# A change to a kernel

A Trainium2 kernel in Tile for eight cores. Each change is traced through the code before it is run; then its result is given, and at the end why.

## The inputs

From the reference program:

~~~python
kernel_name = 'mk_prb_d2_jaxref_r8_cb4391'
~~~

The reference program's inputs, by name, type and shape, before any split over the cores:

~~~text
L0_attn_x: bfloat16 [2, 1024, 128]
L0_attn_ln_w: bfloat16 [128]
L0_attn_ln_b: bfloat16 [128]
L0_attn_qkv_w: bfloat16 [384, 128]
L0_attn_qkv_b: bfloat16 [384]
L0_attn_out_w: bfloat16 [128, 128]
L0_attn_out_b: bfloat16 [128]
L0_ffn_gate_w: bfloat16 [128, 64]
L0_ffn_gate_b: bfloat16 [64]
L0_ffn_w1: bfloat16 [64, 128, 512]
L0_ffn_b1: bfloat16 [64, 512]
L0_ffn_w2: bfloat16 [64, 512, 128]
L0_ffn_b2: bfloat16 [64, 128]
L1_attn_W_rvk: bfloat16 [384, 128]
L1_attn_W_out: bfloat16 [128, 128]
L1_attn_time_decay: bfloat16 [128]
L1_attn_time_first: bfloat16 [128]
L1_ffn_Wg: bfloat16 [128, 8]
L1_ffn_W1: bfloat16 [8, 128, 256]
L1_ffn_b1: bfloat16 [8, 256]
L1_ffn_W2: bfloat16 [8, 256, 128]
L1_ffn_b2: bfloat16 [8, 128]
~~~

## The kernel

This version passes the check below. Parts that the changes do not touch are left out, as marked.

~~~python
import numpy as np
import ml_dtypes
import concourse.bass as bass
from concourse import mybir
F32 = mybir.dt.float32
BF = mybir.dt.bfloat16
I32 = mybir.dt.int32
AF = mybir.ActivationFunctionType
OP = mybir.AluOpType
AX = mybir.AxisListType
GROUPS = [list(range(8))]
LN2 = 0.6931471805599453
def input_shard_spec():
    e8 = ("core_a", "core_b", "hbm")
    return {
        "L0_ffn_w1": (e8, None, None),
        "L0_ffn_b1": (e8, None),
        "L0_ffn_w2": (e8, None, None),
        "L0_ffn_b2": (e8, None),
    }
def _consts():
    r = np.arange(128)
    ident = np.eye(128)
    us = (r[:, None] < r[None, :]).astype(np.float32)
    ones = np.ones((128, 128))
# ... lines 26 to 57 left out
def kernel(tc, ins, outs):
# ... lines 59 to 61 left out
    V, S, G, T = nc.vector, nc.scalar, nc.gpsimd, nc.tensor
    cb_np, cf_np, c8_np, ct_np, io_np, wt_np = _consts()
    d_cb = nc.inline_tensor(cb_np, "k_cb")
    scr = nc.dram_tensor("k_scr", [128, 2048], BF)
# ... lines 66 to 70 left out
    with tc.sbuf_pool(name="sb", bufs=1) as sb, \
# ... lines 72 to 76 left out
        def st(shape, dt, name):
            return sb.tile(shape, dt, name=name)
        def ps1(shape=(128, 512), dt=F32):
            return pM.tile(list(shape), dt, name="m", tag="m")
        cols = [0.0]
        def MM(o, lhsT, rhs, **kw):
            n = 1
            for d in rhs.shape[1:]:
                n *= d
            cols[0] += n * lhsT.shape[0] / 128.0
            T.matmul(o, lhsT=lhsT, rhs=rhs, **kw)
        def ps2():
            return pS.tile([128, 1024], F32, name="S", tag="S")
# ... lines 90 to 155 left out
        ident = cb[:, 0:128]
        blk8 = cb[:, 128:256]
        us = cb[:, 256:384]
        ones = cb[:, 384:512]
# ... lines 160 to 168 left out
        def keep(o):
            MM(o[:, 0:256], lhsT=zw[:, 0:1].to_broadcast([128, 128]), rhs=ident[:, 0:1].to_broadcast([128, 256]), start=False, stop=False, skip_group_check=True)
        v32 = st([128, 8, 16, 32], BF, "v32")
        V.memset(v32[:], 0.0)
        V.memset(v32[:, :, :, 8:9], 1.0)
        def warm(n):
            t = ps1()
            for _ in range(n):
                T.matmul(t[:], lhsT=zw[:, 0:1].to_broadcast([128, 128]), rhs=zw[:, 0:1].to_broadcast([128, 512]), start=True, stop=True, skip_group_check=True)
        def stats(x_ap, n, name):
# ... lines 179 to 190 left out
            return mean, v
        def rstd(v, n, name, scale=1.0 / 128, eps=0):
            t = st([128, n], F32, name + "l")
            r = st([128, n], F32, name + "r")
            S.activation(t[:], v[:], AF.Ln, bias=epsc[:, eps:eps + 1], scale=scale)
            S.activation(r[:], t[:], AF.Exp, scale=-0.5)
            return r
        man = tc.manual_schedule(engines={mybir.EngineType.PE, mybir.EngineType.Activation, mybir.EngineType.DVE})
        man.__enter__()
        warm(5)
        pw = ps1([128, 1024], BF)
        for a in range(3):
            T.transpose(pw[:, a * 128:(a + 1) * 128], qw[:, a, :], ident)
        wqT = st([128, 3, 128], BF, "wqT")
        S.copy(wqT[:].rearrange("p a b -> p (a b)"), pw[:, 0:384])
        lnwf = st([128, 2], F32, "lnwf")
        V.tensor_copy(lnwf[:], lnw[:])
        slot = list(range(8)) + list(range(10, 18))
# ... lines 209 to 216 left out
        def bn10(lo, hi):
            for i in range(lo, hi):
                V.bn_stats(s6a[:, i, :], xs[:, (i + 8) % 10, :])
        def stats10(lo, hi):
            z = slice(lo, hi)
            V.tensor_tensor(ad[:, z], s6a[:, z, 1], s6a[:, z, 4], op=OP.subtract)
            V.tensor_tensor(av[:, z], s6a[:, z, 2], s6a[:, z, 5], op=OP.add)
            V.scalar_tensor_tensor(ad[:, z], ad[:, z], 32.0, ad[:, z], op0=OP.mult, op1=OP.mult)
            V.tensor_tensor(av[:, z], av[:, z], ad[:, z], op=OP.add)
            V.tensor_tensor(am[:, z], s6a[:, z, 1], s6a[:, z, 4], op=OP.add)
            V.tensor_scalar(am[:, z], am[:, z], 0.5, None, op0=OP.mult)
        def rs10(lo, hi):
            z = slice(lo, hi)
            S.activation(al[:, z], av[:, z], AF.Ln, bias=epsc[:, 1:2], scale=(1 + 1e-5) / 128)
            S.activation(ar[:, z], al[:, z], AF.Exp, scale=-0.5)
        s6b = st([128, 8, 6], F32, "s6b")
        sm2 = st([128, 8], F32, "sm2")
        sv2 = st([128, 8], F32, "sv2")
        sd2 = st([128, 8], F32, "sd2")
        rl = st([128, 8], F32, "rl")
        r1b = st([128, 8], F32, "r1b")
        def bn8(lo, hi):
            for i in range(lo, hi):
                V.bn_stats(s6b[:, i, :], xs[:, 10 + i, :])
        def stats8():
            V.tensor_tensor(sd2[:], s6b[:, :, 1], s6b[:, :, 4], op=OP.subtract)
            V.tensor_tensor(sv2[:], s6b[:, :, 2], s6b[:, :, 5], op=OP.add)
            V.scalar_tensor_tensor(sd2[:], sd2[:], 32.0, sd2[:], op0=OP.mult, op1=OP.mult)
            V.tensor_tensor(sv2[:], sv2[:], sd2[:], op=OP.add)
            V.tensor_tensor(sm2[:], s6b[:, :, 1], s6b[:, :, 4], op=OP.add)
            V.tensor_scalar(sm2[:], sm2[:], 0.5, None, op0=OP.mult)
        xn2 = st([128, 10, 128], BF, "xn2")
        hT = st([128, 1280], BF, "hT")
        def h_t(lo, n, act):
            pt = pO.tile([128, 1024], BF, name="hq", tag="O") if n == 2 and lo >= 6 else ps1([128, 1024], BF)
            for i in range(n):
                T.transpose(pt[:, i * 128:(i + 1) * 128], xn2[:, lo + i, :], ident)
            if act:
                S.activation(hT[:, lo * 128:(lo + n) * 128], pt[:, 0:n * 128], AF.Identity, bias=lnwf[:, 1:2], scale=lnwf[:, 0:1])
            else:
                V.tensor_scalar(hT[:, lo * 128:(lo + n) * 128], pt[:, 0:n * 128], lnwf[:, 0:1], lnwf[:, 1:2], op0=OP.mult, op1=OP.add)
        def qk_bias(w, n, two):
            if two:
                t = ps2()
                u, ss = t[:, 0:n], t[:, 512:512 + n]
            elif n == 256:
                t = ps1()
                u, ss = t[:, 0:n], t[:, 256:256 + n]
            else:
                u, ss = ps1()[:], ps1()[:]
            T.matmul(u, lhsT=qbr[:, w * 128:(w + 1) * 128], rhs=ones[:, 0:1].to_broadcast([128, n]), start=True, stop=False)
            return u, ss
        def qk_norm(dst, w, src, n, name, uss):
            u, ss = uss
            T.matmul(u, lhsT=wqT[:, w, :], rhs=src, start=False, stop=True)
            yield
            sq = st([128, n], BF, name + "sq")
            S.activation(sq[:], u, AF.Square)
            yield
            T.matmul(ss, lhsT=blk8, rhs=sq[:], start=True, stop=True)
            lg = st([128, n], F32, name + "lg")
            S.activation(lg[:], ss, AF.Ln, scale=65536.0)
            rn = st([128, n], F32, name + "rn")
            S.activation(rn[:], lg[:], AF.Exp, scale=-0.5, bias=epsc[:, 2:3])
            V.scalar_tensor_tensor(dst, rn[:], 1e12, u, op0=OP.min, op1=OP.mult)
            yield
        qT = st([128, 256], BF, "qT")
        kT = st([128, 1024], BF, "kT")
# ... lines 285 to 288 left out
        def logits(i0):
            pl = lps[i0] = ps1()
            for i in range(4):
                MM(pl[:, i * 72:(i + 1) * 72], lhsT=xT[:, i0 + i, :], rhs=gch[:], start=True, stop=False)
                MM(pl[:, i * 72:(i + 1) * 72], lhsT=xT[:, i0 + i, :], rhs=gcl[:], start=False, stop=True)
        def lgraw(i0):
            S.copy(lgt[:, i0:i0 + 4, :].rearrange("p i e -> p (i e)"), lps[i0][:, 0:288])
        def r_all():
            S.activation(al[:], av[:], AF.Ln, bias=epsc[:, 0:1], scale=1.0 / 128)
            S.activation(r1[:], al[:], AF.Exp, scale=-0.5)
        def x_mm(k):
            pt = ps1([128, 1024], BF)
            for i in range(8):
                T.transpose(pt[:, i * 128:(i + 1) * 128], xs[:, slot[8 * k + i], :], ident)
            return pt
        def x_cp(pt, k, q, n):
            S.copy(xT[:, 8 * k + q:8 * k + q + n, :].rearrange("p a b -> p (a b)"), pt[:, q * 128:(q + n) * 128])
        def v_proj(k):
            pv = ps1()
            for i in range(4):
                T.matmul(pv[:, i * 128:(i + 1) * 128], lhsT=hT[:, (4 * k + i) * 128:(4 * k + i + 1) * 128], rhs=wqT[:, 2, :], start=True, stop=True)
            V.tensor_copy(v32[:, 4 * k:4 * k + 4, :, 0:8], pv[:].rearrange("p (i h d) -> p i h d", i=4, d=8))
        fz = [pO.tile([128, 512], F32, name="fz", tag="O")]
        def fill(n):
            for _ in range(n):
                T.matmul(fz[0][:, 0:128], lhsT=zw[:, 0:1].to_broadcast([128, 128]), rhs=zw[:, 0:1].to_broadcast([128, 128]), start=True, stop=True, skip_group_check=True)
# ... lines 315 to 321 left out
        bk = qk_bias(1, 256, True)
        pg = ps1()
        T.matmul(pg[:, 0:72], lhsT=ones, rhs=gw[:], start=True, stop=True)
        gc = st([128, 72], F32, "gc")
        gch = st([128, 72], BF, "gch")
        gcl = st([128, 72], BF, "gcl")
        def xn2_v(p):
            i = (p + 8) % 10
            V.tensor_scalar(xn2[:, i, :], xs[:, i, :], am[:, p:p + 1], ar[:, p:p + 1], op0=OP.subtract, op1=OP.mult)
        V.scalar_tensor_tensor(gc[:], pg[:, 0:72], -1.0 / 128, gw[:], op0=OP.mult, op1=OP.add)
        V.tensor_copy(gch[:], gc[:])
        V.tensor_tensor(gcl[:], gc[:], gch[:], op=OP.subtract)
        bn10(4, 6)
        for p in range(4):
            xn2_v(p)
        p1 = x_mm(1)
        x_cp(p1, 1, 0, 4)
        fill(3)
        logits(0)
        fill(2)
        h_t(8, 2, True)
        bn10(6, 8)
        h_t(0, 2, False)
        lgraw(0)
        x_cp(p1, 1, 4, 4)
        fz[0] = pO.tile([128, 512], F32, name="fz", tag="O")
        fill(2)
        gq = qk_norm(qT[:], 0, hT[:, 1024:1280], 256, "q", bq)
        gk = qk_norm(kT[:, 0:256], 1, hT[:, 0:256], 256, "k0", bk)
        next(gq)
        next(gk)
        next(gq)
        next(gk)
        bn10(8, 10)
        stats10(4, 10)
        logits(4)
        logits(8)
        fill(3)
        bn8(0, 2)
        rs10(4, 10)
        lgraw(4)
        for p in range(4, 8):
            xn2_v(p)
        next(gq)
        for v in range(4):
            V.tensor_scalar(qm[:, :, v, :], qT[:].rearrange("p (h t) -> p h t", h=2), cf[:, 12 + v:13 + v], 0.0, op0=OP.mult, op1=OP.add)
        for v in range(4, 8):
            G.tensor_scalar(qm[:, :, v, :], qT[:].rearrange("p (h t) -> p h t", h=2), cf[:, 12 + v:13 + v], 0.0, op0=OP.mult, op1=OP.add)
        next(gk)
        h_t(2, 4, False)
        kb = qk_bias(1, 512, False)
        lgraw(8)
        r_all()
        bn8(2, 4)
        fill(4)
        def second_keys():
            g = qk_norm(kT[:, 256:768], 1, hT[:, 256:768], 512, "k1", kb)
            next(g)
            for p in (8, 9):
                xn2_v(p)
            h_t(6, 2, False)
            v_proj(0)
            bn8(4, 8)
            yield
            next(g)
            v_proj(1)
            stats8()
            logits(12)
            yield
            next(g)
            lgraw(12)
            route_a()
            yield
            S.activation(rl[:], sv2[:], AF.Ln, bias=epsc[:, 0:1], scale=1.0 / 128)
            S.activation(r1b[:], rl[:], AF.Exp, scale=-0.5)
            g = qk_norm(kT[:, 768:1024], 1, hT[:, 768:1024], 256, "k2", qk_bias(1, 256, False))
            next(g)
            next(g)
            route_b()
            yield
            next(steps)
            next(g)
            for i in range(16):
                G.tensor_scalar(xn[:, i, :], xs[:, slot[i], :], sr[:, i:i + 1], nmr[:, i:i + 1], op0=OP.mult, op1=OP.add)
            S.activation(wd[:], tdf[:, 0:1], AF.Exp)
            G.tensor_scalar(wd[:], wd[:], -1.0, 0.0, op0=OP.mult, op1=OP.add)
            G.tensor_copy(uf[:], tdf[:, 1:2])
            yield
        sr = st([128, 16], F32, "sr")
        nmr = st([128, 16], F32, "nmr")
        xn = st([128, 16, 128], BF, "xn")
        gbf = st([128, 72], F32, "gbf")
        wT = st([128, 5, 128], BF, "wT")
        owT, roT = wT[:, 0, :], wT[:, 4, :]
        obF = st([128, 128], F32, "obF")
        base = st([128, 2, 128], F32, "base")
        wd = st([128, 1], F32, "wd")
        uf = st([128, 1], F32, "uf")
        tw = st([128, 256], F32, "tw")
        wB = st([128, 256], F32, "wB")
        def scale_max(E, i0, r_):
            E.tensor_tensor(lgt[:, i0:i0 + 8, :], lgt[:, i0:i0 + 8, :], r_.unsqueeze(2).to_broadcast([128, 8, 72]), op=OP.mult)
            E.tensor_tensor(lgt[:, i0:i0 + 8, :], lgt[:, i0:i0 + 8, :], gbf[:].unsqueeze(1).to_broadcast([128, 8, 72]), op=OP.add)
            for i in range(i0, i0 + 8):
                V.max(t8[:, i, :], lgt[:, i, 0:64])
        def route_a():
            G.tensor_copy(gbf[:], gbb[:])
            G.tensor_copy(sr[:, 0:8], r1[:, 2:10])
            scale_max(G, 0, sr[:, 0:8])
        def route_b():
            G.tensor_copy(sr[:, 8:16], r1b[:])
            scale_max(V, 8, r1b[:])
            G.tensor_tensor(nmr[:, 0:8], am[:, 2:10], r1[:, 2:10], op=OP.mult)
            G.tensor_tensor(nmr[:, 8:16], sm2[:], r1b[:], op=OP.mult)
            for z in (slice(0, 8), slice(8, 16)):
                G.tensor_scalar(nmr[:, z], nmr[:, z], -1.0, 0.0, op0=OP.mult, op1=OP.add)
            G.memset(b1[:], 0.0)
            nc.sync.dma_start(out=b1[0:8, :], in_=ins["L0_ffn_b1"][:, :])
            G.memset(b2[:], 0.0)
            nc.sync.dma_start(out=b2[0:8, :], in_=ins["L0_ffn_b2"][:, :])
# ... lines 442 to 445 left out
        def consts2():
            pw2 = ps1([128, 1024], BF)
            T.transpose(pw2[:, 0:128], ow[:], ident)
            for a in range(3):
                T.transpose(pw2[:, (1 + a) * 128:(2 + a) * 128], rw[:, a, :], ident)
            T.transpose(pw2[:, 512:640], row[:], ident)
            V.tensor_copy(wT[:].rearrange("p a b -> p (a b)"), pw2[:, 0:640])
            yield
            po = ps1()
            T.matmul(po[:, 0:128], lhsT=qb[:, 0:1].to_broadcast([128, 128]), rhs=owT, start=True, stop=True)
            V.tensor_tensor(obF[:], po[:, 0:128], obb[:], op=OP.add)
            for h in range(2):
                V.tensor_scalar(base[:, h, :], xs[:, 8 + h, :], am[:, h:h + 1], r1[:, h:h + 1], op0=OP.subtract, op1=OP.mult)
            V.tensor_tensor(base[:], base[:], xs[:, 8:10, :], op=OP.add)
            V.tensor_tensor(base[:], base[:], obF[:].unsqueeze(1).to_broadcast([128, 2, 128]), op=OP.add)
            V.tensor_scalar(tw[:], cf[:, 20:276], wd[:, 0:1], None, op0=OP.mult)
            V.tensor_scalar(wB[:], cf[:, 20:276], 0.0, wd[:, 0:1], op0=OP.mult, op1=OP.add)
        rcv = st([128, 8, 256], BF, "rcv")
        def moe():
            mk = st([128, 16, 8], BF, "mk")
            V.tensor_tensor(mk[:], lgt[:, :, 64:72], t8[:, :, 2:3].to_broadcast([128, 16, 8]), op=OP.is_ge)
            eg = st([128, 16, 11], F32, "eg")
            G.tensor_tensor(eg[:, :, 0:8], lgt[:, :, 64:72], t8[:, :, 0:1].to_broadcast([128, 16, 8]), op=OP.subtract)
            G.tensor_tensor(eg[:, :, 8:11], t8[:, :, 0:3], t8[:, :, 0:1].to_broadcast([128, 16, 3]), op=OP.subtract)
            yield 0
            mkp = mk[:].rearrange("p (k j) e -> p k j e", j=2)
            pt_ = ps1()
            MM(pt_[:, 0:128], lhsT=mk[:].rearrange("p i e -> p (i e)"), rhs=ones, start=True, stop=True)
            totB = st([128, 128], BF, "totB")
            V.tensor_copy(totB[:], pt_[:, 0:128])
            pp = ps1()
            pp4 = pp[:, 0:128].rearrange("p (k j e) -> p k j e", j=2, e=8)
            for j in range(2):
                MM(pp4, lhsT=us, rhs=mkp[:, :, j:j + 1, :].to_broadcast([128, 8, 2, 8]), start=(j == 0), stop=False, skip_group_check=True)
            MM(pp4[:, :, 1, :], lhsT=ident, rhs=mkp[:, :, 0, :], start=False, stop=False, skip_group_check=True)
            yield 0
            MM(pp[:, 0:128], lhsT=totB[:], rhs=wt[:], start=False, stop=True, skip_group_check=True)
            posm = st([128, 2, 8, 8], BF, "posm")
            for j in range(2):
# ... lines 485 to 488 left out
            P = st([128, 2, 8, 64, 8], BF, "P")
            it3 = iota_c[:].rearrange("p (c e) -> p c e", e=8)
            def pbuild(eng, j, k0, n):
                eng.tensor_tensor(P[:, j, k0:k0 + n, :, :], posm[:, j, k0:k0 + n, :].unsqueeze(2).to_broadcast([128, n, 64, 8]),
                                  it3.unsqueeze(1).to_broadcast([128, n, 64, 8]), op=OP.is_equal)
            pbuild(V, 0, 0, 2)
            pbuild(V, 1, 0, 2)
            ppt = ps1([128, 1024], BF)
            for j in range(2):
                T.transpose(ppt[0:64, j * 128:(j + 1) * 128], posx[:, j, :, :].rearrange("p e k -> p (e k)"), ident)
            posT = st([64, 128, 2], BF, "posT")
            V.tensor_copy(posT[:].rearrange("q p j -> q j p"), ppt[0:64, 0:256].rearrange("q (j p) -> q j p", j=2))
            nc.sync.dma_start(out=scr[:, :].rearrange("(c e) (k t) -> (e k) c t", e=8, k=8),
                              in_=posT[:].rearrange("q p j -> q (p j)").unsqueeze(1).to_broadcast([64, 16, 256]))
            PB = st([128, 8, 256], BF, "PB")
            for hb in range(2):
                src0 = bat * 4 if hb == 0 else (1 - bat) * 4
                nc.sync.dma_start(out=PB[:, 4 * hb:4 * hb + 4, :].rearrange("p k t -> p (k t)"), in_=scr[:, bass.ds(src0 * 256, 1024)])
            for k0, n in ((2, 3), (5, 3)):
                for j in range(2):
                    pbuild(V, j, k0, n)
            yield 0
            c2 = consts2()
            pb = ps1()
            order = [(k, j) for k in range(8) for j in range(2)]
            for i, (k, j) in enumerate(order):
                MM(pb[:], lhsT=xn[:, 2 * k + j, :], rhs=P[:, j, k, :, :].rearrange("p c e -> p (c e)"), start=(i == 0), stop=(i == 15))
                if i == 7:
                    S.activation(eg[:], eg[:], AF.Exp)
                    gd = st([128, 16], F32, "gd")
                    V.tensor_reduce(gd[:], eg[:, :, 8:11], axis=AX.X, op=OP.add)
# ... lines 520 to 524 left out
                if i in (9, 11, 13):
                    next(c2, None)
                if i % 2 == 1:
                    yield 0
            bufT = st([128, 64, 8], BF, "bufT")
            V.tensor_copy(bufT[:].rearrange("p c e -> p (c e)"), pb[:])
            PT = st([128, 4, 2048], BF, "PT")
            for s in range(4):
                V.tensor_scalar(PT[:, s, :], PB[:].rearrange("p k t -> p (k t)"), cf[:, s:s + 1], None, op0=OP.is_equal)
            yield 0
            hTs = st([128, 4, 64, 8], BF, "hTs")
            phs = []
            def ffn1(ht):
                ph = ps1()
                MM(ph[:], lhsT=b1[:, ht::4], rhs=ind_e, start=True, stop=False, skip_group_check=True)
                for e in range(8):
                    MM(ph[:, e::8], lhsT=w1[:, e, ht::4], rhs=bufT[:, :, e], start=False, stop=(e == 7), skip_group_check=True)
                phs.append(ph)
            def gelu(ht):
                S.activation(hTs[:, ht, :, :].rearrange("p c e -> p (c e)"), phs[ht][:], AF.Gelu)
            for ht in range(3):
                ffn1(ht)
                yield 0
            for ht in range(3):
                gelu(ht)
            pgs = ps2()
            for s in range(4):
                for i, (k, j) in enumerate(order):
                    MM(pgs[:, s * 8:(s + 1) * 8], lhsT=P[:, j, k, s * 16:(s + 1) * 16, :].rearrange("p c e -> p (c e)"),
                             rhs=gt[:, 2 * k + j, :], start=(i == 0), stop=(i == 15))
            gsm = st([128, 4, 8], F32, "gsm")
# ... lines 556 to 561 left out
            for _ in range(2):
                keep(obuf[max(obuf)])
            py = ps1()
            MM(py[:], lhsT=b2[:], rhs=ind_e, start=True, stop=False, skip_group_check=True)
            for ht in range(4):
                for e in range(8):
                    MM(py[:, e::8], lhsT=w2[:, e, ht, :], rhs=hTs[:, ht, :, e], start=False, stop=(e == 7 and ht == 3), skip_group_check=True)
            yT = st([128, 512], BF, "yT")
            V.tensor_copy(yT[:], py[:])
            yield 0
            pyt = ps1([128, 1024], BF)
            for s in range(4):
                T.transpose(pyt[:, s * 128:(s + 1) * 128], yT[:, s * 128:(s + 1) * 128], ident)
            y = st([128, 4, 128], BF, "y")
            for s in range(4):
                V.tensor_scalar(y[:, s, :], pyt[:, s * 128:(s + 1) * 128], gsl[:, s:s + 1], None, op0=OP.mult)
            yield 0
            snd = st([128, 8, 256], BF, "snd")
            for k in range(4):
                pc = ps1()
                for i in range(4):
                    ti = 4 * k + i
                    for s in range(4):
                        MM(pc[:, i * 128:(i + 1) * 128], lhsT=PT[:, s, (ti // 2) * 256 + ti % 2:(ti // 2) * 256 + 256:2],
                                 rhs=y[:, s, :], start=(s == 0), stop=(s == 3))
                    if i % 2 == 1:
                        yield 0
                V.tensor_copy(snd[:, 2 * k:2 * k + 2, :].rearrange("p c f -> p (c f)"), pc[:])
            with tc.collective(replica_groups=GROUPS, shared_outs=[rcv[:]], sems=1) as cc:
                (sem,) = cc.sems
                n = cc.remote_dma_broadcast_einops(rcv[:], snd[:], remote_sem=sem, rearrange="R p S f -> S p R f")
                cc.wait_inc(sem, n, acquire=[rcv[:]])
        Pf = st([128, 257], F32, "Pf")
        Af = st([128, 257], F32, "Af")
        Bf = st([128, 257], F32, "Bf")
        G.memset(Pf[:, 0:1], -1.0e38)
        G.memset(Af[:, 0:1], 0.0)
        G.memset(Bf[:, 0:1], 0.0)
        M0 = st([128, 256], F32, "M0")
        N0 = st([128, 256], F32, "N0")
        D0 = st([128, 256], F32, "D0")
        SG = st([128, 256], F32, "SG")
        MR = st([128, 256], F32, "MR")
        x1m = st([128, 2, 128], F32, "x1m")
        xb = st([128, 2, 128], F32, "xb")
        def finish_attention(half):
            oh = wk.tile([128, 512], BF, name="oh")
            ol = wk.tile([128, 512], BF, name="ol")
            if half == 0:
                of = st([128, 512], F32, "of")
                S.copy(of[:], obuf[0][:])
                yield
                G.tensor_copy(oh[:], of[:])
                G.tensor_tensor(ol[:], of[:], oh[:], op=OP.subtract)
            else:
                V.tensor_copy(oh[:], obuf[1][:])
                V.tensor_tensor(ol[:], obuf[1][:], oh[:], op=OP.subtract)
            yield
            pq = ps1()
            for g in range(4):
                MM(pq[:, g * 128:(g + 1) * 128], lhsT=oh[:, g * 128:(g + 1) * 128], rhs=ident, start=True, stop=False)
                MM(pq[:, g * 128:(g + 1) * 128], lhsT=ol[:, g * 128:(g + 1) * 128], rhs=ident, start=False, stop=True)
            O3 = pq[:].rearrange("p (h d) -> p h d", d=32)
            rd = wk.tile([128, 16], F32, name="rd")
            V.reciprocal(rd[:], O3[:, :, 8])
            on = wk.tile([128, 128], BF, name="on")
            V.tensor_tensor(on[:].rearrange("p (h d) -> p h d", d=8), O3[:, :, 0:8], rd[:].unsqueeze(2).to_broadcast([128, 16, 8]), op=OP.mult)
            ok = wk.tile([128, 16], F32, name="ok")
            V.tensor_scalar(ok[:], O3[:, :, 8], 1e-20, None, op0=OP.is_ge)
            V.scalar_tensor_tensor(ok[:], O3[:, :, 8], 1e20, ok[:], op0=OP.is_le, op1=OP.mult)
            V.tensor_reduce(okc[:, half:half + 1], ok[:], axis=AX.X, op=OP.add)
            yield
            project(on, half)
            yield
        def project(on, half):
            pt = ps1([128, 1024], BF)
            T.transpose(pt[:, 0:128], on[:], ident)
            onT = wk.tile([128, 128], BF, name="onT")
            V.tensor_copy(onT[:], pt[:, 0:128])
            px = ps1()
            MM(px[:, 0:128], lhsT=onT[:], rhs=owT, start=True, stop=True)
            V.tensor_tensor(xb[:, half, :], px[:, 0:128], base[:, half, :], op=OP.add)
        okc = st([128, 2], F32, "okc")
        def true_max_attention():
            onA = [xn2[:, h, :] for h in range(2)]
            with tc.For_i(0, 8) as v:
                for half in range(2):
                    qd = xn2[:, 2 + half, :]
                    V.tensor_copy(qd, qm[:, half, bass.ds(v, 1), :].rearrange("p o t -> p (o t)"))
                    for gi in range(2):
                        s_ = ps2()
                        for c in range(2):
                            T.matmul(s_[:, c * 512:(c + 1) * 512], lhsT=qd[64 * gi:64 * gi + 64, :],
                                     rhs=kT[64 * gi:64 * gi + 64, c * 512:(c + 1) * 512], start=True, stop=True)
                        mx = wk.tile([128, 1], F32, name="mx")
                        V.tensor_reduce(mx[:], s_[:], axis=AX.X, op=OP.max)
                        V.tensor_scalar(mx[:], mx[:], -float(8 ** 0.5), None, op0=OP.mult)
                        ex = ep.tile([128, 1024], BF, name="E", tag="E")
                        S.activation(ex[:], s_[:], AF.Exp, bias=mx[:, 0:1], scale=float(8 ** 0.5))
                        pt = ps1([128, 1024], BF)
                        for j in range(8):
                            T.transpose(pt[:, j * 128:(j + 1) * 128], ex[:, j * 128:(j + 1) * 128], ident)
                        eT = ep.tile([128, 1024], BF, name="ET", tag="E")
                        V.tensor_copy(eT[:], pt[:])
                        po = ps1()
                        for j in range(8):
                            T.matmul(po[:, 0:9], lhsT=eT[:, j * 128:(j + 1) * 128],
                                     rhs=v32[:, j, bass.ds(v + 8 * gi, 1), 0:9].rearrange("p o d -> p (o d)"), start=(j == 0), stop=(j == 7))
                        rz = wk.tile([128, 1], F32, name="rz")
                        V.reciprocal(rz[:], po[:, 8:9])
                        V.tensor_scalar(onA[half][:, bass.ds(v * 8 + 64 * gi, 8)], po[:, 0:8], rz[:, 0:1], None, op0=OP.mult)
            for half in range(2):
                project(onA[half], half)
        units = [(half, 2 * jj + j, gp) for half in range(2) for jj in range(4) for gp in range(2) for j in range(2)]
        stile, etile = {}, {}
        def a_s(u):
            half, j, gp = units[u]
            s_ = ps2()
            for gi in range(2):
                MM(s_[:, gi * 512:(gi + 1) * 512], lhsT=kT[64 * gi:64 * gi + 64, j * 128:(j + 1) * 128],
                   rhs=qm[64 * gi:64 * gi + 64, half, 4 * gp:4 * gp + 4, :].rearrange("p v t -> p (v t)"), start=True, stop=True)
            stile[u] = s_
        def a_exp(u):
            e_ = ep.tile([128, 2, 4, 128], BF, name="E", tag="E")
            S.activation(e_[:].rearrange("p g v t -> p (g v t)"), stile[u][:], AF.Exp, scale=float(8 ** 0.5))
            etile[u] = e_
        def a_pv(u):
            half, j, gp = units[u]
            if u % 16 == 0:
                obuf[half] = pO.tile([128, 512], F32, name="O", tag="O")
            for gi in range(2):
                g = 2 * gi + gp
                cols[0] += 128
                for v in range(4):
                    T.matmul(obuf[half][32 * v:32 * v + 32, g * 128:(g + 1) * 128], lhsT=v32[:, j, 4 * g + v, :], rhs=etile[u][:, gi, v, :],
                        start=(j == 0 and g == 0), stop=(j == 7), skip_group_check=True)
        obuf = {}
        steps = moe()
        sk = second_keys()
        fin0 = finish_attention(0)
        hold, live = 0, True
        a_s(0)
        for u in range(32):
            cols[0] = 0.0
            a_exp(u)
            if u < 31:
                a_s(u + 1)
            next(sk, None)
            if u == 18:
                a_pv(16)
            if u > 0 and u != 17:
                a_pv(u - 1)
            if u < 6:
                pass
            elif live and hold == 0:
                try:
                    hold = next(steps)
                except StopIteration:
                    live = False
            else:
                hold = max(0, hold - 1)
            if u in (17, 18, 24, 26, 27):
                next(fin0, None)
            if u > 0 and u != 17:
                while cols[0] < (1100 if u < 6 else 1050):
                    keep(obuf[max(obuf)])
        a_pv(31)
        for _ in steps:
            pass
        for _ in finish_attention(1):
            pass
        okb = st([128, 1], BF, "okb")
        V.tensor_tensor(okb[:], okc[:, 0:1], okc[:, 1:2], op=OP.add)
        pk_ = ps1()
        T.matmul(pk_[0:1, 0:1], lhsT=okb[:], rhs=ones[:, 0:1], start=True, stop=True)
        oki = st([1, 1], I32, "oki")
        V.tensor_copy(oki[:], pk_[0:1, 0:1])
        warm(3)
        man.__exit__(None, None, None)
        n_ok = nc.values_load(oki[0:1, 0:1], min_val=0, max_val=4096)
        with tc.If(n_ok < 4096):
            true_max_attention()
        man2 = tc.manual_schedule(engines={mybir.EngineType.PE, mybir.EngineType.Activation, mybir.EngineType.DVE})
        man2.__enter__()
        px = ps1()
        for r in range(8):
            T.matmul(px[:, 0:256], lhsT=ident, rhs=rcv[:, r, :], start=(r == 0), stop=(r == 7))
        x1 = st([128, 2, 128], F32, "x1")
        V.tensor_tensor(x1[:].rearrange("p h d -> p (h d)"), px[:, 0:256], xb[:].rearrange("p h d -> p (h d)"), op=OP.add)
        mv = st([128, 2, 2], F32, "mv")
        s6 = st([128, 2, 6], F32, "s6")
        for h in range(2):
            V.bn_stats(s6[:, h, :], x1[:, h, :])
        for h in range(2):
            V.bn_aggr(mv[:, h, :], s6[:, h, :])
        rs = st([128, 2], F32, "rs")
        S.activation(rs[:], mv[:, :, 1], AF.Ln, bias=epsc[:, 0:1])
        S.activation(rs[:], rs[:], AF.Exp, scale=-0.5)
        xh = st([128, 2, 128], BF, "xh")
        xw = st([128, 2, 128], F32, "xw")
        nm = st([128, 2], F32, "nm")
        for h in range(2):
            V.tensor_scalar(xh[:, h, :], x1[:, h, :], mv[:, h, 0:1], rs[:, h:h + 1], op0=OP.subtract, op1=OP.mult)
        V.scalar_tensor_tensor(nm[:], mv[:, :, 0], -1.0, rs[:], op0=OP.mult, op1=OP.mult)
        warm(4)
        pt = ps1([128, 1024], BF)
        for h in range(2):
            T.transpose(pt[:, h * 128:(h + 1) * 128], xh[:, h, :], ident)
        xnT = st([128, 256], BF, "xnT")
        V.tensor_copy(xnT[:].rearrange("c (p h) -> c h p", h=2), pt[:, 0:256].rearrange("c (h p) -> c h p", h=2))
        for h in range(2):
            G.tensor_scalar(xw[:, h, :], x1[:, h, :], rs[:, h:h + 1], nm[:, h:h + 1], op0=OP.mult, op1=OP.add)
        xl = st([128, 2, 128], BF, "xl")
        G.tensor_tensor(xl[:], xw[:], xh[:], op=OP.subtract)
        kvr = ps2()
        k_, v_, r_ = kvr[:, 0:256], kvr[:, 512:768], kvr[:, 768:1024]
        T.matmul(k_, lhsT=wT[:, 3, :], rhs=xnT[:], start=True, stop=True)
        T.matmul(r_, lhsT=wT[:, 1, :], rhs=xnT[:], start=True, stop=True)
        T.matmul(v_, lhsT=wT[:, 2, :], rhs=xnT[:], start=True, stop=True)
        hm = st([128, 2, 8, 256], BF, "hm")
        pzs = []
        def zmm(i):
            q, t = i // 2, i % 2
            pz = ps1()
            T.matmul(pz[:], lhsT=mb1[:, t::2], rhs=sel8.rearrange("k (e t) -> k e t", e=8)[:, 2 * q:2 * q + 2, 0:1].to_broadcast([128, 2, 256]), start=True, stop=False, skip_group_check=True)
            for e in range(2):
                T.matmul(pz[:, e * 256:(e + 1) * 256], lhsT=m1[:, 2 * q + e, t::2], rhs=xnT[:], start=False, stop=(e == 1), skip_group_check=True)
            pzs.append(pz)
        def zrelu(i, dve=False):
            q, t = i // 2, i % 2
            dst = hm[:, t, 2 * q:2 * q + 2, :].rearrange("p e t -> p (e t)")
            if dve:
                V.tensor_scalar(dst, pzs[i][:], 0.0, None, op0=OP.max)
            else:
                S.activation(dst, pzs[i][:], AF.Relu)
        ea = st([128, 4, 256], F32, "ea")
# ... lines 798 to 802 left out
        S.activation(sa[:], r_, AF.Abs)
        S.activation(SG[:], sa[:], AF.Exp, scale=-1.0)
        for i in range(3):
            zmm(i)
        zrelu(0)
        zrelu(1)
        G.tensor_copy(cs[:, 0:1], Pf[:, 256:257])
        V.tensor_tensor(ea[:, 1, :], k_, Pf[:, 1:257], op=OP.subtract)
        S.activation(ee[:, 1, :], ea[:, 1, :], AF.Exp)
        V.scalar_tensor_tensor(ea[:, 0, :], Pf[:, 0:256], wd[:, 0:1], Pf[:, 1:257], op0=OP.add, op1=OP.subtract)
        S.activation(ee[:, 0, :], ea[:, 0, :], AF.Exp)
        V.scalar_tensor_tensor(M0[:], k_, uf[:, 0:1], Pf[:, 0:256], op0=OP.add, op1=OP.max)
        zmm(3)
# ... lines 816 to 821 left out
        with tc.collective(replica_groups=GROUPS, shared_outs=[ca[:]], sems=1) as cc:
            (sem,) = cc.sems
            n = cc.remote_dma_broadcast_einops(ca[:], cs[:], remote_sem=sem, repeat="R p f -> S p R f")
            cc.wait_inc(sem, n, acquire=[ca[:]])
        V.scalar_tensor_tensor(ea[:, 3, :], k_, uf[:, 0:1], M0[:], op0=OP.add, op1=OP.subtract)
        G.tensor_tensor(ea[:, 2, :], Pf[:, 0:256], M0[:], op=OP.subtract)
        TM = st([128, 256], F32, "TM")
        G.tensor_tensor(TM[:], tw[:], M0[:], op=OP.subtract)
        ptl = pO.tile([128, 1024], BF, name="ptl", tag="O")
        for h in range(2):
            T.transpose(ptl[:, h * 128:(h + 1) * 128], xl[:, h, :], ident)
        xlT = st([128, 256], BF, "xlT")
        zrelu(2)
# ... lines 835 to 838 left out
        plg = pO.tile([128, 512], F32, name="plg", tag="O")
        for h in range(2):
            T.matmul(plg[:, 8 * h:8 * h + 8], lhsT=xnT[:, h::2], rhs=wg[:], start=True, stop=False)
            T.matmul(plg[:, 8 * h:8 * h + 8], lhsT=xlT[:, 128 * h:128 * h + 128], rhs=wg[:], start=False, stop=True)
        lg = st([128, 2, 8], F32, "lg")
        g8 = st([128, 2, 8], F32, "g8")
        ge = st([128, 2, 8], F32, "ge")
        gs = st([128, 2], F32, "gs")
        gk = st([128, 2, 8], F32, "gk")
        S.activation(ee[:, 3, :], ea[:, 3, :], AF.Exp)
        V.tensor_copy(lg[:].rearrange("p h e -> p (h e)"), plg[:, 0:16])
        for h in range(2):
            V.max(g8[:, h, :], lg[:, h, :])
        V.tensor_tensor(ge[:], lg[:], g8[:, :, 0:1].to_broadcast([128, 2, 8]), op=OP.subtract)
        S.activation(ge[:], ge[:], AF.Exp)
        S.activation(ee[:, 2, :], ea[:, 2, :], AF.Exp)
        zrelu(4)
        zmm(6)
        S.activation(SG[:], SG[:], AF.Ln, bias=epsc[:, 3:4])
        V.tensor_tensor(gk[:], lg[:], g8[:, :, 1:2].to_broadcast([128, 2, 8]), op=OP.is_ge)
        V.tensor_tensor(ev[:, 1, :], ee[:, 3, :], v_, op=OP.mult)
        V.tensor_reduce(gs[:], ge[:], axis=AX.X, op=OP.add)
        V.reciprocal(gs[:], gs[:])
        V.tensor_tensor(gk[:], gk[:], gs[:].unsqueeze(2).to_broadcast([128, 2, 8]), op=OP.mult)
        V.tensor_tensor(ge[:], ge[:], gk[:], op=OP.mult)
        G.tensor_tensor(D0[:], ee[:, 2, :], Bf[:, 0:256], op=OP.mult)
# ... lines 865 to 869 left out
        def second(q, h):
            pm = ps1()
            T.matmul(pm[:], lhsT=ones, rhs=mb2[:, q * 512:(q + 1) * 512], start=True, stop=False, skip_group_check=True)
            for e in range(4):
                for t in range(2):
                    T.matmul(pm[:, e * 128:(e + 1) * 128], lhsT=hm[:, t, 4 * q + e, h::2], rhs=m2[:, 4 * q + e, t, :],
                             start=False, stop=(e == 3 and t == 1), skip_group_check=True)
            pms[q, h] = pm
        pms, prods = {}, {}
        def acc(q, h):
            pr = st([128, 4, 128], BF, "pr%d%d" % (q, h))
            V.tensor_tensor(pr[:], pms[q, h][:].rearrange("p (e d) -> p e d", d=128),
                            ge[:, h, 4 * q:4 * q + 4].unsqueeze(2).to_broadcast([128, 4, 128]), op=OP.mult)
            prods[q, h] = pr
        def summ(q, h):
            for e in range(4):
                T.matmul(pf[:, h * 512:h * 512 + 128], lhsT=ident, rhs=prods[q, h][:, e, :], start=(q == 0 and e == 0), stop=False)
        pf = ps2()
        second(0, 0)
# ... lines 889 to 896 left out
        V.tensor_scalar(fa[:], TM[:], cp[:, 0:1], 60.0, op0=OP.add, op1=OP.min)
        V.tensor_scalar(cl[:], cl[:], cp[:, 0:1], None, op0=OP.subtract)
        fe = st([128, 256], F32, "fe")
        S.activation(fe[:], fa[:], AF.Exp)
        S.activation(cl[:], cl[:], AF.Exp)
        V.scalar_tensor_tensor(MR[:], r_, 0.0, SG[:], op0=OP.min, op1=OP.subtract)
        zrelu(6)
        second(0, 1)
# ... lines 905 to 909 left out
        V.scalar_tensor_tensor(D0[:], fe[:], cab[:, 1:2], D0[:], op0=OP.mult, op1=OP.add)
        S.activation(D0[:], D0[:], AF.Ln)
        V.scalar_tensor_tensor(N0[:], fe[:], cab[:, 0:1], N0[:], op0=OP.mult, op1=OP.add)
        acc(0, 0)
        second(1, 0)
        V.tensor_tensor(D0[:], MR[:], D0[:], op=OP.subtract)
        S.activation(D0[:], D0[:], AF.Exp)
        acc(0, 1)
        second(1, 1)
# ... lines 919 to 927 left out
        for h in range(2):
            T.matmul(pf[:, h * 512:h * 512 + 128], lhsT=yw[:, h::2], rhs=roT, start=False, stop=True)
        V.tensor_tensor(x2[:].rearrange("p (h d) -> p h d", h=2), pf[:].rearrange("p (h d) -> p h d", h=2)[:, :, 0:128], x1[:], op=OP.add)
        man2.__exit__(None, None, None)
# ... lines 932 to 938 left out
~~~

## The check

Each version is built for the chip and then run in the instruction-level simulator with its race detector on. The run must end, and the outputs must be finite and agree with the reference within bounds. A version can fail by a data race, a semaphore race, a deadlock, NaN or inf, wrong values, a read of memory that it has not written, or a refusal by the build. The simulator fills memory that was never written with NaN and refuses most reads of bytes that still belong to an earlier tile. Tile gives a tile its slot at its first write; tiles of one tag take their slots in the order in which the code first writes them, while other ready work may be reordered; a deadlock over slots is found when the kernel is built.

## Change 1, to the kernel above

~~~diff
--- before.py
+++ after.py
@@ -377,6 +377,7 @@
         def second_keys():
             g = qk_norm(kT[:, 256:768], 1, hT[:, 256:768], 512, "k1", kb)
             next(g)
+            next(g)
             for p in (8, 9):
                 xn2_v(p)
             h_t(6, 2, False)
@@ -384,16 +385,15 @@
             bn8(4, 8)
             yield
             next(g)
+            stats8()
+            yield
             v_proj(1)
-            stats8()
             logits(12)
-            yield
-            next(g)
-            lgraw(12)
-            route_a()
-            yield
             S.activation(rl[:], sv2[:], AF.Ln, bias=epsc[:, 0:1], scale=1.0 / 128)
             S.activation(r1b[:], rl[:], AF.Exp, scale=-0.5)
+            route_a()
+            yield
+            lgraw(12)
             g = qk_norm(kT[:, 768:1024], 1, hT[:, 768:1024], 256, "k2", qk_bias(1, 256, False))
             next(g)
             next(g)
@@ -604,6 +604,16 @@
         MR = st([128, 256], F32, "MR")
         x1m = st([128, 2, 128], F32, "x1m")
         xb = st([128, 2, 128], F32, "xb")
+        def tposes(pq, oh, ol, gs):
+            for g in gs:
+                MM(pq[:, g * 128:(g + 1) * 128], lhsT=oh[:, g * 128:(g + 1) * 128], rhs=ident, start=True, stop=False)
+                MM(pq[:, g * 128:(g + 1) * 128], lhsT=ol[:, g * 128:(g + 1) * 128], rhs=ident, start=False, stop=True)
+        rsum = []
+        def sum_received():
+            px = ps1()
+            for r in range(8):
+                T.matmul(px[:, 0:256], lhsT=ident, rhs=rcv[:, r, :], start=(r == 0), stop=(r == 7))
+            rsum.append(px)
         def finish_attention(half):
             oh = wk.tile([128, 512], BF, name="oh")
             ol = wk.tile([128, 512], BF, name="ol")
@@ -613,14 +623,22 @@
                 yield
                 G.tensor_copy(oh[:], of[:])
                 G.tensor_tensor(ol[:], of[:], oh[:], op=OP.subtract)
+                yield
+                pq = ps1()
+                tposes(pq, oh, ol, range(4))
             else:
-                V.tensor_copy(oh[:], obuf[1][:])
-                V.tensor_tensor(ol[:], obuf[1][:], oh[:], op=OP.subtract)
-            yield
-            pq = ps1()
-            for g in range(4):
-                MM(pq[:, g * 128:(g + 1) * 128], lhsT=oh[:, g * 128:(g + 1) * 128], rhs=ident, start=True, stop=False)
-                MM(pq[:, g * 128:(g + 1) * 128], lhsT=ol[:, g * 128:(g + 1) * 128], rhs=ident, start=False, stop=True)
+                def grp(t, gp):
+                    return t[:].rearrange("p (a b t) -> p a b t", a=2, b=2)[:, :, gp, :]
+                V.tensor_copy(grp(oh, 0), grp(obuf[1], 0))
+                V.tensor_tensor(grp(ol, 0), grp(obuf[1], 0), grp(oh, 0), op=OP.subtract)
+                yield
+                pq = ps1()
+                tposes(pq, oh, ol, (0, 2))
+                yield
+                V.tensor_copy(grp(oh, 1), grp(obuf[1], 1))
+                V.tensor_tensor(grp(ol, 1), grp(obuf[1], 1), grp(oh, 1), op=OP.subtract)
+                tposes(pq, oh, ol, (1, 3))
+                sum_received()
             O3 = pq[:].rearrange("p (h d) -> p h d", d=32)
             rd = wk.tile([128, 16], F32, name="rd")
             V.reciprocal(rd[:], O3[:, :, 8])
@@ -631,11 +649,23 @@
             V.scalar_tensor_tensor(ok[:], O3[:, :, 8], 1e20, ok[:], op0=OP.is_le, op1=OP.mult)
             V.tensor_reduce(okc[:, half:half + 1], ok[:], axis=AX.X, op=OP.add)
             yield
-            project(on, half)
-            yield
-        def project(on, half):
+            if half:
+                V.tensor_tensor(okb[:], okc[:, 0:1], okc[:, 1:2], op=OP.add)
+                project(on, half, ok_count)
+            else:
+                project(on, half)
+            yield
+        okb = st([128, 1], BF, "okb")
+        oki = st([1, 1], I32, "oki")
+        def ok_count():
+            pk_ = ps1()
+            T.matmul(pk_[0:1, 0:1], lhsT=okb[:], rhs=ones[:, 0:1], start=True, stop=True)
+            V.tensor_copy(oki[:], pk_[0:1, 0:1])
+        def project(on, half, between=None):
             pt = ps1([128, 1024], BF)
             T.transpose(pt[:, 0:128], on[:], ident)
+            if between:
+                between()
             onT = wk.tile([128, 128], BF, name="onT")
             V.tensor_copy(onT[:], pt[:, 0:128])
             px = ps1()
@@ -697,6 +727,7 @@
                         start=(j == 0 and g == 0), stop=(j == 7), skip_group_check=True)
         obuf = {}
         steps = moe()
+        fin1 = finish_attention(1)
         sk = second_keys()
         fin0 = finish_attention(0)
         hold, live = 0, True
@@ -711,7 +742,7 @@
                 a_pv(16)
             if u > 0 and u != 17:
                 a_pv(u - 1)
-            if u < 6:
+            if u < 7:
                 pass
             elif live and hold == 0:
                 try:
@@ -722,30 +753,26 @@
                 hold = max(0, hold - 1)
             if u in (17, 18, 24, 26, 27):
                 next(fin0, None)
+            if u == 31:
+                for _ in steps:
+                    pass
+                next(fin1)
             if u > 0 and u != 17:
                 while cols[0] < (1100 if u < 6 else 1050):
                     keep(obuf[max(obuf)])
+        next(fin1)
         a_pv(31)
         for _ in steps:
             pass
-        for _ in finish_attention(1):
+        for _ in fin1:
             pass
-        okb = st([128, 1], BF, "okb")
-        V.tensor_tensor(okb[:], okc[:, 0:1], okc[:, 1:2], op=OP.add)
-        pk_ = ps1()
-        T.matmul(pk_[0:1, 0:1], lhsT=okb[:], rhs=ones[:, 0:1], start=True, stop=True)
-        oki = st([1, 1], I32, "oki")
-        V.tensor_copy(oki[:], pk_[0:1, 0:1])
-        warm(3)
         man.__exit__(None, None, None)
         n_ok = nc.values_load(oki[0:1, 0:1], min_val=0, max_val=4096)
         with tc.If(n_ok < 4096):
             true_max_attention()
         man2 = tc.manual_schedule(engines={mybir.EngineType.PE, mybir.EngineType.Activation, mybir.EngineType.DVE})
         man2.__enter__()
-        px = ps1()
-        for r in range(8):
-            T.matmul(px[:, 0:256], lhsT=ident, rhs=rcv[:, r, :], start=(r == 0), stop=(r == 7))
+        px = rsum[0]
         x1 = st([128, 2, 128], F32, "x1")
         V.tensor_tensor(x1[:].rearrange("p h d -> p (h d)"), px[:, 0:256], xb[:].rearrange("p h d -> p (h d)"), op=OP.add)
         mv = st([128, 2, 2], F32, "mv")
~~~

### Trace

1. The diff, in order.
 - `second_keys`: a second `next(g)` in trip 0; `stats8()` alone after the third `next(g)`; `v_proj(1)`, `logits(12)`, `rl`, `r1b`, `route_a()` in one trip; `lgraw(12)` moves ahead of the k2 block. Touches PSUM tag `m`, `kT`, `v32`, `lgt`, `r1b`.
 - New helpers `tposes`, `sum_received` (tag `m`, reads `rcv`) and the list `rsum`.
 - `finish_attention`: half 0 keeps its steps; half 1 is split by column group through `grp`.
 - `okb`, `oki`, `ok_count` move in front of `project`, which gains `between`.
 - `fin1` is created early; `u < 6` becomes `u < 7`; at `u == 31` the moe steps are drained and `fin1` is advanced.
 - The old tail, `warm(3)` and the `px` loop go; `px = rsum[0]`.

2. Trips of `second_keys`. Old and new both reach the `next(steps)` part at u=4. New u=0: k1 projection matmul, Square, `xn2_v`, `h_t(6,2)`, `v_proj(0)`, `bn8(4,8)`. u=1: third `next(g)` (the `ss` matmul, Ln, Exp, write of `kT[:, 256:768]`), `stats8`. u=2: `v_proj(1)`, `logits(12)`, `rl`, `r1b`, `route_a`. u=3: `lgraw(12)`, k2 twice, `route_b`. u=4: `next(steps)`, third k2 step. Generator `g` still gets three advances for k1 and three for k2, and `qk_norm` has three yields, so no StopIteration escapes.

3. Is anything read before it is written there? `stats8` at u=1 needs `s6b` rows 4..7, written by `bn8(4, 8)` at u=0. `rl` at u=2 needs `sv2` from u=1. `route_a` needs `lgt` rows 0..7, copied by `lgraw(0)` and `lgraw(4)` before the loop. `route_b` at u=3 scales rows 8..15; `lgraw(12)` stands just before it and `lgraw(8)` long before. `a_s(4)`, issued at u=3, is the first read of kT column 256, written at u=1. `v32` block 4 is first used by `a_pv(8)` at u=9, and `v_proj(1)` is at u=2; its `hT[:, 768:1024]` comes from `h_t(6,2)` at u=0. Every reader follows its writer in the code, and dependencies are tracked from there.

4. Can tag `m` run out in these trips? The pool sizes are in left-out lines. Old peak: `kb` u, `logits(12)`, `ss`, three at once. New: u=0 holds `kb` u plus `pv`; u=1 holds u plus `ss`, both dead after the `kT` write; u=2 holds `pv`, then `logits(12)`, released by `lgraw(12)` before the k2 tile is written. The peak falls to two.

5. The shift to `u < 7`. By the printed yields, `pb` runs over about u=9..16 and `ffn1` over u=18..20. `fin0` takes `m` tiles at u=24 and 26. What can moe hold across a yield there? In printed parts, one `pc`, whose second half and copy follow without needing `fin0`. `fin0` uses `pq` alone at u=24, and `pt` then `px` at u=26 with `pt` released by the `onT` copy. Two or three slots suffice. The `keep` in moe comes around u=21, when `obuf` has key 1 and a slot. At u=4 the step called from `second_keys` only needs `lgt` and `t8`, ready from u=3.

6. Half 0 of `finish_attention` has the same four yields as before, so trips 17, 18, 24, 26, 27 do the same work. `S.copy` at u=17 still precedes `a_pv(16)` at u=18.

7. Half 1, first piece: is group 0 final at u=31? Units 28 and 29 are j=6,7 with gp=0; 30 and 31 are j=6,7 with gp=1. `a_pv(29)` runs at u=30 and `a_pv(30)` at u=31 before `next(fin1)`. `g = 2 * gi + gp` gives g in {0, 2} for gp=0, and `"p (a b t) -> p a b t"` with index b=gp selects exactly columns 0:128 and 256:384. `a_pv(31)` writes g=1,3 only, so the copied columns are complete.

8. But `keep(obuf[max(obuf)])` may write `o[:, 0:256]` after that read, and `a_pv(31)` writes the same bank while DVE reads it. Could PE and DVE collide? The Trainium skill's PSUM page warns that two engines in one bank and quadrant raise an error. Tile serializes same-bank accesses of two engines within a tensor, so PE waits for the DVE reads. `keep` multiplies by `zw`, already used as the zero weights, with `start=False`, so sums stay. The second DVE piece follows `a_pv(31)` in code and waits for it.

9. `pq` bits: each group does `start=True`, then `start=False`, back to back. The PSUM page of the Trainium skill says `first_mm` clears bits over the bank, not data; a closed group is not added to again, so order 0,2,1,3 is harmless. The `ol` subtraction has one PSUM input and one SBUF input, legal for VectorE.

10. Is the tail a slot deadlock? First writes on `m` after the drain: `pq`, `rsum` px, `pt`, `pk_`, `project` px. `rsum` stays open until the `x1` add, which needs `xb`, which needs `project`'s px. With three slots: `pq` in A, `rsum` in B, `pt` in C. `pq`'s readers (`rd`, `on`, `ok`) precede the transposes, so `pk_` takes A. `project`'s px then needs A or C: the `oki` copy frees A and the `onT` copy frees C, both ahead of it on DVE. A strict rotation would point px at B, but slots come from a free pool, so B is not required.

11. Across the `If`: `rsum` holds one slot; `true_max_attention` uses `pt` then `po`, and `project` without `between` uses `pt` then `px`, each freed by DVE. Two slots suffice. The branch rewrites `xb`, not the held bank, and the add follows it.

12. `sum_received` reads `rcv` after the drained collective with `acquire=[rcv[:]]`; the drain at u=31 precedes it. Everything the collective needs (`snd`) is earlier on PE, so PE waiting there blocks nobody's send. `okb` reads both `okc` columns, column 0 from u=24. `okb`, `oki`, `okc`, `rcv` are bound before the generators run. The removed `warm(3)` had no reader.

13. Forecast: no fault was met. The riskiest new access is the PSUM sum held open from before `project` through the `If`; `V.tensor_copy(onT[:], pt[:, 0:128])` and the `oki` copy free the slots that the chain needs. The remaining doubt is the unseen pool sizes and the held slot across the conditional. A pass is expected.

Verdict before the run: it passes the check (chance of passing: 82 in 100).

### Result

The version deadlocked.

~~~text
concourse.bass_interp.DeadlockException: Deadlock detected!
Tile m_1396 (needed by I-1374, BassTileConditionalBlock from kernel.py::771) is waiting for a slot of tag 'm' (without tag= or offset=, a tile's tag is its name) of pool 'pM' (bufs=3); only 1 of that tag's slots is held (by m_1331), but this control-flow block can't start until as many are free as its body uses.
If the tiles on a line above must be live at the same time, raise bufs= for their tag or give some of them another tag.
Core 0, ins I-1530, InstTensorTensor from kernel.py::777 deadlocked waiting for instruction I-1519, InstTensorTensor from kernel.py::673 to complete in instruction I-1530
Core 0, ins I-1530, InstTensorTensor from kernel.py::777 deadlocked waiting for instruction I-1526, InstTensorTensor from kernel.py::673 to complete in instruction I-1530
Core 0, ins I-1533, InstBNStats from kernel.py::781 deadlocked waiting for instruction I-1530, InstTensorTensor from kernel.py::777 to complete in instruction I-1533
Core 0, ins I-1534, InstBNStats from kernel.py::781 deadlocked waiting for instruction I-1530, InstTensorTensor from kernel.py::777 to complete in instruction I-1534
Core 0, ins I-1534, InstBNStats from kernel.py::781 deadlocked waiting for instruction I-1533, InstBNStats from kernel.py::781 to start in instruction I-1534
Core 0, ins I-1535, InstBNStatsAggregate from kernel.py::783 deadlocked waiting for instruction I-1533, InstBNStats from kernel.py::781 to complete in instruction I-1535
Core 0, ins I-1535, InstBNStatsAggregate from kernel.py::783 deadlocked waiting for instruction I-1534, InstBNStats from kernel.py::781 to start in instruction I-1535
Core 0, ins I-1536, InstBNStatsAggregate from kernel.py::783 deadlocked waiting for instruction I-1535, InstBNStatsAggregate from kernel.py::783 to start in instruction I-1536
Core 0, ins I-1538, InstActivation from kernels/tile_own_c
~~~

## Trying a fix

The message says the block at line 771, the `tc.If`, needs more free slots of tag `m` than there are: `pM` has `bufs=3` and `m_1331` holds one. The only `m` tile read after the block is `px` of `sum_received`, kept in `rsum` until the `x1` add (I-1530, line 777). The body takes twelve `m` tiles: `pt` and `po` in four trips of the unrolled loops, then `pt` and `px` in two `project` calls. Its demand is all three slots before it starts, while two are free. Step 11 counted two as enough. The holder's reader, the `x1` add, reads `xb`, which the block rewrites, so it cannot go ahead of the block. The early sum needs a slot outside the body's tags `m` and `S`. Tag `O` serves: its last tile, `obuf[1]`, is finished before `sum_received`, and `ptl` comes after the add.

~~~diff
--- before.py
+++ after.py
@@ -611,5 +611,5 @@
         rsum = []
         def sum_received():
-            px = ps1()
+            px = pO.tile([128, 512], F32, name="px", tag="O")
             for r in range(8):
                 T.matmul(px[:, 0:256], lhsT=ident, rhs=rcv[:, r, :], start=(r == 0), stop=(r == 7))
~~~

With the sum in tag `O`, no `m` tile is read after the block, so all three slots can come free for it. Even one slot of `O` would do: `obuf[1]` is last read by the second DVE piece, ahead of the sum, and `ptl` is written after the `x1` add. The tile is one bank, no larger than the others of the tag, so PSUM does not grow. A fault hidden behind the deadlock remains possible, such as a race around the earlier read of `rcv`. Chance of passing: 87 in 100.

The patched version passed the check.

The pass confirms that the held sum's slot of tag `m` stopped the block, and that tag `O` had room for the sum. The demand of all three slots is inferred from the refusal with two free, and the order of `O` tiles rests partly on left-out lines. The patch cures the fault and keeps the early sum; it gives up one `O` slot until the `x1` add. It was not run on a chip.

## Why change 1 failed

The rule that decides the case is the message's own: a control-flow block "can't start until as many are free as its body uses". A tile opened before an `If` and released only by a reader behind it that depends on the block, as the `x1` add does here through `xb`, is taken from what the block can be given.

In the original kernel the sum's `px = ps1()` came after the `If`, so no `m` tile was held across the block.

On a chip. The build stops while the instructions are being ordered, so no program exists and nothing reaches a chip.

The trace in hindsight. Step 11 went wrong: "`rsum` holds one slot; ... Two slots suffice." It looked at the right place but counted the tiles live at one moment inside the arm, as for straight-line code. Tile schedules everything inside an `If` as a discrete unit, so the block's demand has to be met at entry.

Step 10's chain ahead of the block may stand, and step 4's inference of at least three slots agrees with `bufs=3`. However, step 10 noted that `rsum` stays open until the `x1` add and did not carry that into the arm's demand.

Step 13 named the held sum as the riskiest access and kept the held slot across the conditional as a remaining doubt, but still expected a pass, resting on `V.tensor_copy(onT[:], pt[:, 0:128])` and the `oki` copy. Those free other slots and leave the held one taken. The patched version moves only that tile to tag `O`, and it passes.

To carry over. When a change opens a tile before a control-flow block such as a `tc.If` and reads it after the block, check its tag against every tile the body takes from that tag: as the message here puts it, the block "can't start until as many are free as its body uses", which can be more than a count of the tiles live at one moment in the code suggests.
